# A change to a kernel

A Trainium2 kernel in raw Bass. Each change is traced through the code before it is run; then its result is given, and at the end why.

## The inputs

The reference program's inputs, by name, type and shape:

~~~text
x: float32 [2, 128, 256]
ctx_1024: float32 [2, 2048, 128]
mask_BxS2_bf1: bool [2, 2048]
L0_xattn_Wq: float32 [256, 2048]
L0_xattn_Wk: float32 [128, 1024]
L0_xattn_Wv: float32 [128, 1024]
L0_xattn_Wo: float32 [2048, 256]
L0_attn_W_in: float32 [256, 512]
L0_attn_conv_w: float32 [256, 256, 4]
L0_attn_conv_b: float32 [256]
L0_attn_W_x: float32 [256, 160]
L0_attn_W_dt: float32 [128, 256]
L0_attn_b_dt: float32 [256]
L0_attn_A_log: float32 [256, 16]
L0_attn_D: float32 [256]
L0_attn_W_out: float32 [256, 256]
L0_ffn_w1: float32 [1024, 256]
L0_ffn_w2: float32 [256, 1024]
L1_xattn_Wq: float32 [256, 256]
L1_xattn_bq: float32 [256]
L1_xattn_Wk: float32 [128, 256]
L1_xattn_bk: float32 [256]
L1_xattn_Wv: float32 [128, 256]
L1_xattn_bv: float32 [256]
L1_xattn_Wkv_dca: float32 [128, 512]
L1_xattn_bkv_dca: float32 [512]
L1_xattn_qn_w: float32 [16]
L1_xattn_qn_b: float32 [16]
L1_xattn_kn_w: float32 [16]
L1_xattn_kn_b: float32 [16]
L1_xattn_kn_dca_w: float32 [16]
L1_xattn_kn_dca_b: float32 [16]
L1_xattn_Wo: float32 [256, 256]
L1_xattn_bo: float32 [256]
L1_attn_qkv: float32 [256, 768]
L1_attn_o_proj: float32 [256, 256]
L1_attn_gamma: float32 [256]
L1_attn_beta: float32 [256]
L1_ffn_gate_W_packed: int32 [2048, 128]
L1_ffn_gate_scales: float32 [2048, 8]
L1_ffn_up_W_packed: int32 [2048, 128]
L1_ffn_up_scales: float32 [2048, 8]
L1_ffn_down_W_packed: int32 [256, 1024]
L1_ffn_down_scales: float32 [256, 64]
L2_xattn_Wq: float32 [256, 2048]
L2_xattn_Wk: float32 [128, 1024]
L2_xattn_Wv: float32 [128, 1024]
L2_xattn_Wo: float32 [2048, 256]
L2_attn_q_w: float32 [256, 256]
L2_attn_q_b: float32 [256]
L2_attn_k_w: float32 [256, 256]
L2_attn_k_b: float32 [256]
L2_attn_v_w: float32 [256, 256]
L2_attn_v_b: float32 [256]
L2_attn_o_w: float32 [256, 256]
L2_attn_o_b: float32 [256]
L2_attn_q_norm_gamma: float32 [16]
L2_attn_q_norm_beta: float32 [16]
L2_attn_k_norm_gamma: float32 [16]
L2_attn_k_norm_beta: float32 [16]
L2_ffn_norm_w: float32 [256]
L2_ffn_router_w: float32 [32, 256]
L2_ffn_w1: float32 [32, 256, 256]
L2_ffn_w2: float32 [32, 128, 256]
L2_ffn_sg: float32 [256, 256]
L2_ffn_su: float32 [256, 256]
L2_ffn_sd: float32 [256, 256]
L3_xattn_Wq: float32 [256, 2048]
L3_xattn_Wk: float32 [128, 1024]
L3_xattn_Wv: float32 [128, 1024]
L3_xattn_Wo: float32 [2048, 256]
L3_attn_in_proj_w: float32 [1288, 256]
L3_attn_out_proj_w: float32 [256, 512]
L3_attn_D: float32 [8]
L3_attn_dt_bias: float32 [8]
L3_attn_A_log: float32 [8]
L3_attn_bnorm_w: float32 [128]
L3_attn_cnorm_w: float32 [128]
L3_attn_ln_w: float32 [256]
L3_attn_ln_b: float32 [256]
L3_ffn_gate_w: float32 [8, 256]
L3_ffn_w13: float32 [8, 512, 256]
L3_ffn_w2: float32 [8, 256, 256]
L3_ffn_sw1: float32 [256, 256]
L3_ffn_sw2: float32 [256, 256]
L3_ffn_sw3: float32 [256, 256]
L3_ffn_expert_bias: float32 [8]
~~~

## The kernel

This version passes the check below. Parts that the changes do not touch are left out, as marked.

~~~python
from collections import namedtuple
from contextlib import ExitStack
import numpy as np
import concourse.bass as bass
from concourse import mybir
from concourse.alu_op_type import AluOpType as ALU
ACT = mybir.ActivationFunctionType
AX_X = mybir.AxisListType.X
F32 = mybir.dt.float32
BF16 = mybir.dt.bfloat16
F16 = mybir.dt.float16
I32 = mybir.dt.int32
U8 = mybir.dt.uint8
P = 128
B = 2
# ... lines 16 to 18 left out
CTX = 2048
CD = 128
KT = CTX // P
# ... lines 22 to 24 left out
RUN = tuple(range(12))
# ... lines 26 to 33 left out
class Chain:
    def __init__(self, eng, sem, start):
        self.eng, self.sem, self.n = eng, sem, start
    def __call__(self, ins):
        self.n += 1
        ins.then_inc(self.sem, 1)
        self.eng.wait_ge(self.sem, self.n)
class Shared:
    pass
def begin(nc, stack, dram):
    k = Shared()
    k.nc, k.dram = nc, dram
    def sb(name, shape, dt=F32):
        return stack.enter_context(nc.sbuf_tensor(name, shape, dt))
# ... lines 48 to 52 left out
    k.identh = sb("identh", [P, P], F16)
    k.ones = sb("ones", [P, P])
    k.zeros = sb("zeros", [P, 2 * D])
    k.zero = sb("zero", [P, 1])
# ... lines 57 to 64 left out
    k.ctx = sb("ctx", [P, 2, B * KT, CD], F16)
    k.ctxT = sb("ctxT", [P, 2, B, CTX], F16)
    k.arena = [sb(f"arena{i}", [P, ARENA]) for i in range(2)]
    k.ps = stack.enter_context(nc.psum_tensor("ps", [P, 8, 512], F32))
    k.psh = k.ps[:].rearrange("p a n -> p (a n)").bitcast(F16).rearrange("p (a n) -> p a n", a=8)
    k.psi = k.ps[:].rearrange("p a n -> p (a n)").bitcast(I32).rearrange("p (a n) -> p a n", a=8)
    k.g = semaphores(nc, stack, "g", "ctx_loaded ctxT_loaded ctx_high ctx_low x_loaded const_id const_zero const_ones const_copied "
                               "var_ready std_ready xn_ready xnT_psum xnT_ready dve_chain act_chain pool_chain "
                               "w_loaded0 w_loaded1 out_stored ln_chain "
                               "raw_loaded w_exp w_scaled w_bits w_coded w_turned codes_loaded")
    free = [i for i in range(256) if nc.free_contains(i)]
    k.turns = [range(max(free) + 1 - SEMS[0], max(free) + 1),
               range(max(free) + 1 - SEMS[0] - SEMS[1], max(free) + 1 - SEMS[0])]
    k.dve_n = k.act_n = k.pool_n = 0
    k.w_count = [0, 0]
# ... lines 80 to 85 left out
        last = nc.vector.bn_stats(k.stats[:, b, :], x[:, b, :])
    chain(last)
    for b in range(B):
        last = nc.vector.bn_aggr(k.mv[:, b, :], k.stats[:, b, :])
# ... lines 90 to 94 left out
        last = nc.vector.tensor_scalar(out[:, b, :], x[:, b, :], k.mv[:, b, 0:1], k.rstd[:, b:b + 1],
                                       ALU.subtract, ALU.mult)
    last.then_inc(g.xn_ready, 1)
    k.dve_n = chain.n
def ln_scalar(k, act, n):
    act.wait_ge(k.g.var_ready, n + 1)
    k.nc.scalar.activation(k.std[:], k.rstd[:], ACT.Sqrt, bias=k.zero[:]).then_inc(k.g.std_ready, 1)
def keep_busy(k, bank, count):
    for _ in range(count):
        k.nc.tensor.matmul(k.ps[:, bank, :], k.identh[:], k.ctxT[:, 0, 0, 0:512], start=True, stop=True)
def xT_tensor(k, pe, src, bank, n, cols=None):
    pe.wait_ge(k.g.xn_ready, n + 1)
    for c in range(DC):
        for b in range(B):
            part = src[:, b, c * P:(c + 1) * P] if cols is None else src[:, b, c:D:DC]
            last = k.nc.tensor.transpose(k.ps[:, bank, c * T + b * P:c * T + (b + 1) * P], part, k.ident[:])
    last.then_inc(k.g.xnT_psum, 1)
def xT_scalar(k, act, dst, bank):
    act.wait_ge(k.g.xnT_psum, k.xt + 1)
    k.nc.scalar.copy(dst.rearrange("p c t -> p (c t)"), k.ps[:, bank, :]).then_inc(k.g.xnT_ready, 1)
def load(k, sp, slot, names):
    sem = (k.g.w_loaded0, k.g.w_loaded1)[slot]
    at = 0
    for name in names:
        src = k.dram[name]
        n = src.shape[1]
        dst = k.arena[slot][:, at:at + n]
# ... lines 122 to 125 left out
        elif src.shape[0] == 8:
            for a in range(8):
                sp.dma_start(dst[16 * a:16 * a + 16, :], src[a].partition_broadcast(16)).then_inc(sem, 16)
                k.w_count[slot] += 16
        else:
            sp.dma_start(dst, src[0].partition_broadcast(P) if src.shape[0] == 1 else src).then_inc(sem, 16)
# ... lines 132 to 137 stand in the diff
        out.append(k.arena[slot][:, at:at + n])
        at += n
    return out
def wait_weights(k, eng, slot, loaded):
    eng.wait_ge((k.g.w_loaded0, k.g.w_loaded1)[slot], loaded)
def flat(ap):
    return ap.rearrange("p a b -> p (a b)")
def c3(ap, a):
# ... lines 146 to 151 stand in the diff
ASC = 16.0
DEEP = 5
BODY = 4
UNITS = 2 * BODY
PRIMED = 3
LASTI = XH // BODY - 1
def iterations(eng, body):
    body(0, True, False)
    with eng.Fori(1, LASTI) as i:
        body(i, False, False)
    body(LASTI, False, True)
def unit(i, u, final):
    return (i, u) if u < UNITS else None if final else (i + 1, u - UNITS)
def xattn_layer(k, name, slot, loaded, stage_loads):
    nc, g = k.nc, k.g
    n = k.ln
    ps = k.ps
    wdram = k.dram[f"{name}_w"]
    experts = {"L2_xattn": 0, "L3_xattn": 4}.get(name)
    if experts == 0:
        k.coded0 = k.stack.enter_context(nc.sbuf_tensor("coded0", [P, WE], BF16))
    with ExitStack() as stack:
# ... lines 174 to 193 stand in the diff
        tick = sb("tick", [P, 2])
        if experts is not None:
            weigh = Weigh(sb("round", [P, WE]), sb("exp", [P, FE // 2, WE // BLK]), sb("inv", [P, FE // 2, WE // BLK]))
        oT = sb("oT", [P, T])
        oh = sb("oh", [P, T])
        wq = [w[:, i, 0:2 * DC * HD].rearrange("p (h c d) -> p h c d", h=2, c=DC) for i in range(2)]
        wkT = [w[:, i, 512:640] for i in range(2)]
        wv = [w[:, i, 640:768] for i in range(2)]
        wo = [w[:, i, 768:768 + 2 * D].rearrange("p (h d) -> p h d", h=2) for i in range(2)]
        wq_sem = (s.wq0, s.wq1)
        wv_sem = (s.wv0, s.wv1)
        s_read = (s.s_read0, s.s_read1)
        t_hi = (s.t_hi0, s.t_hi1)
# ... lines 207 to 212 stand in the diff
            return None if u % 2 or (first and u == 0) else (i, u // 2 - 1) if u else (i - 1, BODY - 1)
        def projected(i, u, final):
            return None if final or u not in (2, 6) else (i + 1, u // 4)
        def split(i, u, final):
            return None if final or u not in (3, 7) else (i + 1, u // 4)
        with nc.Block() as block:
            @block.sync
            def _(sp):
                def load_q(i, j):
                    sp.dma_start(w[:, j, 0:640], wdram[2 * i + j, :, 0:640])\
                        .then_inc(wq_sem[j], 16)
                def load_v(i, j):
                    sp.dma_start(w[:, j, 640:GW], wdram[2 * i + j, :, 640:GW])\
                        .then_inc(wv_sem[j], 16)
                def turn_high(i, u, early):
                    sp.wait_ge(s.p_high, 2 * (UNITS * i + u) + 2)
                    if not early:
                        sp.wait_ge(s.mixed_hi, UNITS * i + u - 1)
                    sp.dma_start_transpose(pt[:, u % 2, 0, :, :], pp[:, u % 2, 0, :]).then_inc(t_hi[u % 2], 16)
                def turn_low(i, u, early):
                    sp.wait_ge(s.p_low, 2 * (UNITS * i + u) + 2)
# ... lines 234 to 245 stand in the diff
                        early = first and u < 2
                        if u == 0 and not final:
                            sp.wait_ge(s.qk_psum, 2 * i + 1)
                            load_q(i + 1, 0)
                        if u == 4 and not final:
                            sp.wait_ge(s.qk_psum, 2 * i + 2)
                            load_q(i + 1, 1)
                        if u == 3 and not first:
                            sp.wait_ge(s.out_done, BODY * i)
                            load_v(i, 1)
# ... lines 256 to 263 stand in the diff
                    body(i, i == 0, i == LASTI)
            @block.tensor
            def _(pe):
                nc.tensor.matmul(OUT, k.ident[:], k.zeros[:], start=True, stop=True, skip_group_check=True)
                keep_busy(k, 1, 4)
                xT_tensor(k, pe, k.xn, 0, n)
# ... lines 270 to 277 stand in the diff
                            last = nc.tensor.matmul(PREP[:, h * T:(h + 1) * T], wq[j][:, h, c, :], k.xnT[:, c, :],
                                                    start=(c == 0), stop=(c == DC - 1))
                    last.then_inc(s.qT_psum, 1)
                def qk_project(i, j):
                    pe.wait_ge(s.qT_ready, 2 * i + j + 1)
                    nc.tensor.matmul(PREP, wkT[j], qT[:].rearrange("p h t -> p (h t)"),
                                     start=True, stop=True).then_inc(s.qk_psum, 1)
                def scores(i, u, first):
                    h, b = u // 2, u % 2
                    pe.wait_ge(s.qk_ready, 2 * i + h // 2 + 1)
                    for at in range(4):
                        if at % 2 == 0 and not first:
                            pe.wait_ge(s_read[at // 2], UNITS * i + u)
                        for a, (qp, cp) in enumerate(PARTS):
                            last = nc.tensor.matmul(ps[:, at, :], qk[:, h // 2, qp, h % 2, b * P:(b + 1) * P],
                                                    k.ctxT[:, cp, b, at * 512:(at + 1) * 512],
                                                    start=(a == 0), stop=(a == len(PARTS) - 1))
                        if at % 2:
                            last.then_inc(s.s_ready, 1)
                def mix_high(i, u):
                    h, b = u // 2 % 2, u % 2
                    pe.wait_ge(t_hi[b], 16 * (BODY * i + u // 2) + 16)
                    for kt in range(KT):
                        for cp in range(2):
                            last = nc.tensor.matmul(O[h][:, b * P:(b + 1) * P], k.ctx[:, cp, b * KT + kt, :],
                                                    pt[:, b, 0, kt, :], start=(kt == 0 and cp == 0), stop=False,
                                                    skip_group_check=True)
                    last.then_inc(s.mixed_hi, 1)
                def mix_low(i, u):
                    h, b = u // 2 % 2, u % 2
                    pe.wait_ge(t_lo[b], 16 * (BODY * i + u // 2) + 16)
                    for kt in range(KT):
                        last = nc.tensor.matmul(O[h][:, b * P:(b + 1) * P], k.ctx[:, 0, b * KT + kt, :],
# ... lines 311 to 319 stand in the diff
                    pe.wait_ge(s.oh_ready, BODY * i + h + 1)
                    for b in range(B):
                        last = nc.tensor.matmul(OUT[:, b * D:(b + 1) * D], oh[:, b * P:(b + 1) * P],
                                                wo[h // 2][:, h % 2, :], start=False, stop=True,
                                                skip_group_check=True)
                    last.then_inc(s.out_done, 1)
                def body(i, first, final):
# ... lines 327 to 332 stand in the diff
                        if group:
                            q_project(*group, False)
# ... lines 335 to 358 stand in the diff
                def qk_high(i, j):
                    act.wait_ge(s.qk_psum, 2 * i + j + 1)
# ... lines 361 to 369 stand in the diff
                        act.wait_ge(s.r_ready, UNITS * i + u + 1)
                        if not early:
                            act.wait_ge(t_hi[u % 2], 16 * (BODY * i + u // 2))
                    nc.scalar.mul(pp[:, u % 2, 0, at], sm[:, u % 2, at], rr[:, u % 2:u % 2 + 1]).then_inc(s.p_high, 1)
                def mixed_copy(i, h):
                    act.wait_ge(s.mixed_lo, UNITS * i + 2 * h + 2)
                    nc.scalar.mul(oT[:], O[h % 2], 1.0 / XPUP).then_inc(s.oT_ready, 1)
                def values_copy(i, h, early):
                    act.wait_ge(s.oh_psum, BODY * i + h + 1)
                    if not early:
                        act.wait_ge(s.out_done, BODY * i + h)
                    nc.scalar.copy(oh[:], TAIL[h % 2]).then_inc(s.oh_ready, 1)
                def body(i, first, final):
                    for u in range(UNITS):
                        ahead, head = unit(i, u + 2, final), head_before(i, u, first)
                        group, parts = projected(i, u, final), split(i, u, final)
                        if ahead:
                            probs(*ahead)
                        if head:
                            mixed_copy(*head)
# ... lines 390 to 410 stand in the diff
            def _(pool):
                if experts is not None:
                    experts_pool(k, pool, weigh, experts)
# ... lines 414 to 420 stand in the diff
                nc.vector.tensor_scalar(anyone[:], anyone[:], XPUP, None, ALU.mult).then_inc(s.mask_ready, 1)
                dve.wait_ge(s.mask_ready, 3)
                def q_low(i, j):
                    dve.wait_ge(s.qk_high, 2 * i + j + 1)
                    nc.vector.scalar_tensor_tensor(qk[:, j, 1, :, :].rearrange("p h t -> p (h t)"), PREP, QUP,
                                                   qk[:, j, 0, :, :].rearrange("p h t -> p (h t)"),
                                                   ALU.mult, ALU.subtract).then_inc(s.qk_ready, 1)
                def maxima(i, u, half, early):
                    b = u % 2
# ... lines 430 to 452 stand in the diff
                    if half == 0 and not early:
                        dve.wait_ge(t_lo[u % 2], 16 * (BODY * i + u // 2))
                    nc.vector.scalar_tensor_tensor(pp[:, u % 2, 1, at], sm[:, u % 2, at], rr[:, u % 2:u % 2 + 1],
                                                   pp[:, u % 2, 0, at], ALU.mult, ALU.subtract).then_inc(s.p_low, 1)
                def body(i, first, final):
                    for u in range(UNITS):
                        ahead, after, parts = unit(i, u + 2, final), unit(i, u + 3, final), split(i, u, final)
                        if ahead:
                            invert(*ahead)
# ... lines 462 to 468 stand in the diff
                        if parts:
                            q_low(*parts)
                        if experts is not None and u == 0:
                            expert_exponents(k, dve, weigh, experts + i)
                        if experts is not None and u == 3:
                            expert_rounds(k, dve, weigh, experts + i)
                q_low(0, 0)
# ... lines 476 to 491 stand in the diff
                    iterations(dve, body)
# ... lines 493 to 498 stand in the diff
                                        k.x[:].rearrange("p b d -> p (b d)"), ALU.add).then_inc(g.dve_chain, 1)
                dve.wait_ge(g.dve_chain, k.dve_n)
    k.ln += 1
    k.xt += 1
MN, MK, MR = 16, 4, 128
# ... lines 504 to 517 left out
def mamba_layer(k, name, slot, loaded, stage_loads):
# ... lines 519 to 525 left out
    with ExitStack() as stack:
        def sb(nm, shape, dt=F32):
            return stack.enter_context(nc.sbuf_tensor(f"{name}_{nm}", shape, dt))
        s = semaphores(nc, stack, name, "a_capped pad_zero three_ready sel_ready xz_psum xc_ready conv_psum u_ready "
                 "dr_psum dr_ready bc_psum bc_split b_psum c_psum dz_psum dz_abs z_ready exp_ready log_ready a_exp a_ready "
                 "delta_ready dA_ready dBu_ready scan_done hc_ready y_psum gated out_psum", k.turns[slot])
# ... lines 532 to 543 left out
        A = sb("A", [P, DC, MN])
        unused = sb("unused", [P, 1])
        own = 34 * P
        dA = k.arena[slot][:, own:own + 3 * NHALF * T].rearrange("p (a n t) -> p a n t", a=3, n=NHALF)
        sel = k.arena[slot][0:COPIES, own + 3 * NHALF * T:own + 3 * NHALF * T + MN * P].bitcast(BF16)\
# ... lines 549 to 552 left out
        with nc.Block() as block:
# ... lines 554 to 568 left out
            def _(pe):
# ... lines 570 to 572 left out
                wait_weights(k, pe, slot, loaded)
# ... lines 574 to 602 left out
                def spread(bank, first, sem):
# ... lines 604 to 606 left out
                    last.then_inc(sem, 1)
# ... lines 608 to 640 left out
                for b in range(B):
                    nc.tensor.matmul(ps[:, 4 + b, 0:D], z[:, 1, b * P:(b + 1) * P], w_out[:, 1, :],
                                     start=False, stop=True, skip_group_check=True).then_inc(s.out_psum, 1)
            @block.scalar
            def _(act):
# ... lines 646 to 648 left out
                nc.scalar.activation(A[:], A[:], ACT.Exp, bias=k.zero[:]).then_inc(s.a_exp, 1)
                nc.scalar.activation(unused[:], k.zero[:], ACT.Silu, bias=k.zero[:])
                wait_weights(k, act, slot, loaded)
# ... lines 652 to 668 left out
                nc.scalar.copy(dr, ps[:, 3, 0:T]).then_inc(s.dr_ready, 1)
                nc.scalar.activation(unused[:], k.zero[:], ACT.Exp, bias=k.zero[:])
                act.wait_ge(s.dz_abs, 1)
                nc.scalar.activation(ze, za, ACT.Exp, bias=k.zero[:]).then_inc(s.exp_ready, 1)
# ... lines 673 to 677 left out
                for i, (half, c) in enumerate(units):
                    if i == 3:
                        act.wait_ge(s.scan_done, 1)
                    for q in range(NHALF):
                        at = half * NHALF + q
                        last = nc.scalar.activation(dA[:, i % 3, q, :], delta[:, c, :], ACT.Exp, bias=k.zero[:],
                                                    scale=A[:, c, at:at + 1])
                    last.then_inc(s.dA_ready, 1)
            @block.vector
            def _(dve):
                ln_vector(k, dve, k.x, k.xn, LN_EPS, n)
                chain = Chain(dve, g.dve_chain, k.dve_n)
                wait_weights(k, dve, slot, loaded)
# ... lines 691 to 773 left out
def bit_layer(k, name, slot, loaded, stage_loads):
# ... lines 775 to 778 left out
    with ExitStack() as stack:
        def sb(nm, shape, dt=F32):
            return stack.enter_context(nc.sbuf_tensor(f"{name}_{nm}", shape, dt))
# ... lines 782 to 796 left out
        with nc.Block() as block:
# ... lines 798 to 836 left out
            def _(act):
                ln_scalar(k, act, n)
                act.wait_ge(s.xqT_psum, 1)
                nc.scalar.copy(flat(xqT[:]), psb[:, 1, 0:DC * T]).then_inc(s.xqT_ready, 1)
# ... lines 841 to 847 left out
                for b in range(B):
                    act.wait_ge(s.hqT_psum, b + 1)
                    nc.scalar.copy(hqT[:, :, b * P:(b + 1) * P], c3(psb[:, 6 + b, 0:FH], FC)).then_inc(s.hqT_ready, 1)
            @block.vector
            def _(dve):
                wait_weights(k, dve, slot, loaded)
# ... lines 854 to 897 left out
def causal_layer(k, name, slot, loaded, stage_loads):
# ... lines 899 to 901 left out
    with ExitStack() as stack:
        def sb(nm, shape, dt=F32):
            return stack.enter_context(nc.sbuf_tensor(f"{name}_{nm}", shape, dt))
        s = semaphores(nc, stack, name, "y_ready yT_psum yT_ready q_psum q_ready v_psum v_ready s_psum m_ready p_exp "
# ... lines 906 to 913 left out
        mx = sb("mx", [P, B])
        rs = sb("rs", [P, B])
        with nc.Block() as block:
# ... lines 917 to 920 left out
            def _(pe):
# ... lines 922 to 928 left out
                wait_weights(k, pe, slot, loaded)
# ... lines 930 to 950 left out
                pe.wait_ge(s.p_ready, 1)
# ... lines 952 to 968 left out
            def _(act):
# ... lines 970 to 972 left out
                nc.scalar.copy(flat(yT[:]), ps[:, 0, :]).then_inc(s.yT_ready, 1)
                act.wait_ge(s.q_psum, 2)
                nc.scalar.copy(flat(qkT[:, 1, :, :]), ps[:, 2, :]).then_inc(s.q_ready, 1)
                act.wait_ge(s.v_psum, 1)
                nc.scalar.copy(flat(v[:]), ps[:, 3, :]).then_inc(s.v_ready, 1)
                act.wait_ge(s.m_ready, 1)
                for b in range(B):
                    last = nc.scalar.activation(p[:, b, :], p[:, b, :], ACT.Exp, bias=mx[:, b:b + 1],
                                                accum_out=rs[:, b:b + 1])
                last.then_inc(s.p_exp, 1)
                act.wait_ge(s.pT_psum, 1)
                nc.scalar.copy(flat(pT[:]), ps[:, 5, 0:T]).then_inc(s.pT_ready, 1)
                act.wait_ge(s.o_psum, 1)
                nc.scalar.copy(flat(oT[:]), ps[:, 6, :]).then_inc(s.o_ready, 1)
            @block.vector
            def _(dve):
# ... lines 989 to 993 left out
                wait_weights(k, dve, slot, loaded)
# ... lines 995 to 1004 left out
                nc.vector.tensor_reduce(mx[:], p[:], AX_X, ALU.max, negate=True).then_inc(s.m_ready, 1)
# ... lines 1006 to 1009 left out
                last.then_inc(s.p_ready, 1)
# ... lines 1011 to 1020 left out
def fp4_layer(k, name, slot, loaded, stage_loads):
# ... lines 1022 to 1029 left out
    with ExitStack() as stack:
        def sb(nm, shape, dt=F32):
            return stack.enter_context(nc.sbuf_tensor(f"{name}_{nm}", shape, dt))
        s = semaphores(nc, stack, name, "a_ready z_ready w_ready g_psum gelu_ready inter_ready out_psum", k.turns[slot])
# ... lines 1034 to 1039 left out
        with nc.Block() as block:
# ... lines 1041 to 1068 left out
            def _(act):
                ln_scalar(k, act, n)
                def spread(i):
                    act.wait_ge(s.a_ready, i + 1)
                    at, width = parts[i]
                    nc.scalar.mul(ints[:, at:at + width], ints[:, at:at + width], 4097.0).then_inc(s.z_ready, 1)
# ... lines 1075 to 1079 left out
                for q in range(NG):
# ... lines 1081 to 1083 left out
                    nc.scalar.activation(gelu[:, q % RING, :], ps[:, BANKS[q % RING], 0:T], ACT.Gelu_apprx_tanh,
                                         bias=k.zero[:], scale=FP4_UNIT).then_inc(s.gelu_ready, 1)
            @block.vector
            def _(dve):
# ... lines 1088 to 1098 left out
                def weights(i):
# ... lines 1100 to 1106 left out
                    if i == 0:
                        wait_weights(k, dve, slot, loaded)
# ... lines 1109 to 1139 left out
HS = 0.25
# ... lines 1141 to 1144 left out
def heads_layer(k, name, slot, loaded, stage_loads):
# ... lines 1146 to 1148 left out
    GROUPS = B * NH // 4
    with ExitStack() as stack:
        def sb(nm, shape, dt=F32):
            return stack.enter_context(nc.sbuf_tensor(f"{name}_{nm}", shape, dt))
# ... lines 1153 to 1163 left out
        mx = sb("mx", [P, GROUPS, 4])
        rs = sb("rs", [P, GROUPS, 4])
        o = sb("o", [P, B, NH, HW])
        oT = sb("oT", [P, DC, T])
        with nc.Block() as block:
# ... lines 1169 to 1172 left out
            def _(pe):
# ... lines 1174 to 1199 left out
                def scores(u):
                    b, c, half = u // 4, u // 2 % 2, u % 2
                    pe.wait_ge(s.qT_ready, b + 1)
                    pe.wait_ge(s.km_ready, 2 * b + half + 1)
                    if u >= 2:
                        pe.wait_ge(s.p_cent, u - 1)
                    nc.tensor.matmul(ps[:, 6 + u % 2, :], qT[:, b, c, :],
                                     km[:, b, c, 4 * half:4 * half + 4, :].rearrange("p h t -> p (h t)"),
                                     start=True, stop=True).then_inc(s.s_psum, 1)
# ... lines 1209 to 1246 left out
            def _(act):
# ... lines 1248 to 1269 left out
                for u in range(GROUPS):
                    act.wait_ge(s.p_cent, u + 1)
                    nc.scalar.activation(flat(p[:, u % 2, :, :]), flat(p[:, u % 2, :, :]), ACT.Exp, bias=k.zero[:],
                                         scale=HS).then_inc(s.p_exp, 1)
# ... lines 1274 to 1371 left out
def moe_layer(k, name, slot, loaded, stage_loads):
# ... lines 1373 to 1375 left out
    wdram = k.dram[f"{name}_experts"]
    with ExitStack() as stack:
        def sb(nm, shape, dt=F32):
            return stack.enter_context(nc.sbuf_tensor(f"{name}_{nm}", shape, dt))
# ... lines 1380 to 1390 left out
        mx = sb("mx", [P, B])
# ... lines 1392 to 1597 left out
def fine_xattn_layer(k, name, slot, loaded, stage_loads):
# ... lines 1599 to 1605 left out
    GROUPS = B * KT // FGR
    UN = NH * B
    wkv_h, bkv_h = (w.rearrange("p (h e) -> p h e", h=NH) for w in (wkv, bkv))
    with ExitStack() as stack:
        def sb(nm, shape, dt=F32):
            return stack.enter_context(nc.sbuf_tensor(f"{name}_{nm}", shape, dt))
# ... lines 1612 to 1623 left out
        sm = sb("sm", [P, 2, CTX])
        pp = sb("pp", [P, 2, 2, CTX], F16)
        pt = sb("pt", [P, 2, 2, KT, P], F16)
        bias = scr[:, 0:CTX // 2].bitcast(BF16)
        onesh = sb("onesh", [2, P], F16)
        mx = sb("mx", [P, 2, 2])
        tick = sb("tick", [P, 2])
        nm = sb("nm", [P, 2])
        rs = sb("rs", [P, 2])
        raw = sb("raw", [P, 2])
        rr = sb("rr", [P, 2])
# ... lines 1635 to 1665 left out
        O = [ps[:, 4 + c % 2, c // 2 * T:(c // 2 + 1) * T] for c in range(4)]
        KEYS = [ps[:, 4 + i, :].rearrange("p (c t) -> p c t", c=DC) for i in range(2)]
        OUT = ps[:, 7, :]
        with nc.Block() as block:
# ... lines 1670 to 1709 left out
            def _(pe):
# ... lines 1711 to 1784 left out
                def scores(u):
                    h, b = u // 2, u % 2
                    pe.wait_ge(s.qm_ready, h + 1)
                    for at in range(4):
                        if at % 2 == 0 and u:
                            pe.wait_ge(s_read[at // 2], u)
                        for a, (qp, kp) in enumerate(PARTS):
                            last = nc.tensor.matmul(ps[:, at, :], qm[:, h % 4, qp, b * P:(b + 1) * P],
                                                    knT[:, kp, h // 8, b, at * 512:(at + 1) * 512],
                                                    start=(a == 0), stop=(a == len(PARTS) - 1))
                        if at % 2:
                            last.then_inc(s.s_ready, 1)
# ... lines 1797 to 1856 left out
            def _(act):
# ... lines 1858 to 1907 left out
                def probs(u):
                    act.wait_ge(s.m_ready, u + 1)
                    nc.scalar.activation(sm[:, u % 2, :], sm[:, u % 2, :], ACT.Exp, bias=nm[:, u % 2:u % 2 + 1],
                                         scale=HS, accum_out=rs[:, u % 2:u % 2 + 1]).then_inc(s.p_ready, 1)
                def p_high(u):
# ... lines 1913 to 1943 left out
            def _(dve):
# ... lines 1945 to 1978 left out
                def scale(gi):
# ... lines 1980 to 2075 left out
                def maximum(u):
                    dve.wait_ge(s.s_read0, u + 1)
                    dve.wait_ge(s.s_read1, u + 1)
                    nc.vector.scalar_tensor_tensor(nm[:, u % 2:u % 2 + 1], mx[:, u % 2, 0:1], mx[:, u % 2, 1:2],
                                                   negs[:], ALU.max, ALU.mult).then_inc(s.m_ready, 1)
# ... lines 2081 to 2086 left out
                def p_low(u):
                    for half in range(2):
# ... lines 2089 to 2092 left out
                        nc.vector.scalar_tensor_tensor(pp[:, u % 2, 1, at], sm[:, u % 2, at], rr[:, u % 2:u % 2 + 1],
                                                       pp[:, u % 2, 0, at], ALU.mult, ALU.subtract)\
                            .then_inc(s.p_low, 1)
# ... lines 2096 to 2135 left out
def ssd_layer(k, name, slot, loaded, stage_loads):
# ... lines 2137 to 2140 left out
    with ExitStack() as stack:
        def sb(nm, shape, dt=F32):
            return stack.enter_context(nc.sbuf_tensor(f"{name}_{nm}", shape, dt))
# ... lines 2144 to 2157 left out
        A = sb("A", [P, SH])
# ... lines 2159 to 2166 left out
        with nc.Block() as block:
# ... lines 2168 to 2172 left out
            def _(pe):
# ... lines 2174 to 2181 left out
                wait_weights(k, pe, slot, loaded)
# ... lines 2183 to 2216 left out
                for b in range(B):
                    pe.wait_ge(s.m_ready, b + 1)
# ... lines 2219 to 2237 left out
            def _(act):
                ln_scalar(k, act, n)
                ln_scalar(k, act, n + 1)
                wait_weights(k, act, slot, loaded)
                nc.scalar.activation(A[:], a_log, ACT.Exp, bias=k.zero[:]).then_inc(s.a_exp, 1)
                act.wait_ge(s.uT_psum, 1)
                nc.scalar.copy(flat(uT[:]), ps[:, 0, :]).then_inc(s.uT_ready, 1)
                act.wait_ge(s.ms_ready, 1)
                nc.scalar.activation(ms[:], ms[:], ACT.Sqrt, bias=k.zero[:]).then_inc(s.rms_ready, 1)
                act.wait_ge(s.dt_abs, 1)
                nc.scalar.activation(te[:], ta[:], ACT.Exp, bias=k.zero[:]).then_inc(s.dt_exp, 1)
                act.wait_ge(s.dt_exp, 1)
                nc.scalar.activation(tl[:], te[:], ACT.Ln, bias=k.ones[:, 0:1]).then_inc(s.dt_log, 1)
                for b in range(B):
                    act.wait_ge(s.zx_psum, b + 1)
                    nc.scalar.activation(sz[:, b, :], ps[:, 3 + b, :], ACT.Silu, bias=k.zero[:]).then_inc(s.z_ready, 1)
                    nc.scalar.copy(xv[:, b, :], ps[:, 5 + b, :]).then_inc(s.x_ready, 1)
                act.wait_ge(s.bcT_psum, 1)
                nc.scalar.copy(bcT[:].rearrange("p b j t -> p (b j t)"), ps[:, 7, :]).then_inc(s.bcT_ready, 1)
                for b in range(B):
                    act.wait_ge(s.l_ready, 2 + b)
                    nc.scalar.activation(lm[:, b, :, :], lm[:, b, :, :], ACT.Exp, bias=k.zero[:]).then_inc(s.l_exp, 1)
                for b in range(B):
                    act.wait_ge(s.yT_psum, b + 1)
                    nc.scalar.copy(yT[:, :, b * P:(b + 1) * P], c3(ps[:, 3 + b, :], SI // P)).then_inc(s.yT_ready, 1)
            @block.vector
            def _(dve):
# ... lines 2265 to 2269 left out
                wait_weights(k, dve, slot, loaded)
# ... lines 2271 to 2318 left out
                for b in range(B):
                    dve.wait_ge(s.l_exp, b + 1)
                    nc.vector.tensor_tensor(lm[:, b, :, :], lm[:, b, :, :],
                                            gm[:, b:b + 1, :].broadcast_to([P, SH, P]), ALU.mult).then_inc(s.m_ready, 1)
# ... lines 2323 to 2338 left out
SPARE, RAW_MIDDLE, RAW_LAST, TURNED = 10752, 4096, 4608, 2048
# ... lines 2340 to 2356 left out
    at = SPARE + (e - 1 if e < 4 else e - 4) * WE // 2
    return k.arena[k.even if e < 4 else k.odd][:, at:at + WE // 2].bitcast(BF16)
def load_experts(k, sp, first, last):
    for e in range(first, last + 1):
        sp.dma_start(raw_expert(k, e), k.dram["L3_ffn_experts"][:, e * WE:(e + 1) * WE]).then_inc(k.g.raw_loaded, 16)
# ... lines 2362 to 2380 left out
    half = WE // 2
# ... lines 2382 to 2416 left out
def fp8_layer(k, name, slot, loaded, stage_loads):
# ... lines 2418 to 2421 left out
    with ExitStack() as stack:
        def sb(nm, shape, dt=F32):
            return stack.enter_context(nc.sbuf_tensor(f"{name}_{nm}", shape, dt))
        s = semaphores(nc, stack, name, "l_psum l_sig m_ready diag_ready sgu_psum ssilu sh_ready shT_psum shT_ready "
# ... lines 2426 to 2459 left out
        with nc.Block() as block:
# ... lines 2461 to 2464 left out
            def _(pool):
                pool.wait_ge(s.m_ready, 1)
# ... lines 2467 to 2473 left out
            def _(pe):
# ... lines 2475 to 2477 left out
                wait_weights(k, pe, slot, loaded)
# ... lines 2479 to 2559 left out
            def _(act):
# ... lines 2561 to 2563 left out
                nc.scalar.activation(sc[:].rearrange("p b e -> p (b e)"), ps[:, 1, 0:B * FE], ACT.Sigmoid,
                                     bias=k.zero[:]).then_inc(s.l_sig, 1)
                act.wait_ge(s.sgu_psum, 1)
                nc.scalar.activation(flat(silu[:, 0, :, :]), ps[:, 4, :], ACT.Silu, bias=k.zero[:]).then_inc(s.ssilu, 1)
                def copy_piece(i):
                    act.wait_ge(s.pieces, i + 1)
                    nc.scalar.copy(piece_to(i), piece_bank(i)).then_inc(s.pieces_act, 1)
# ... lines 2571 to 2579 left out
                nc.scalar.copy(flat(hT[:]), ps[:, 7, :]).then_inc(s.shT_ready, 1)
# ... lines 2581 to 2590 left out
            def _(dve):
# ... lines 2592 to 2594 left out
                wait_weights(k, dve, slot, loaded)
# ... lines 2596 to 2632 left out
                nc.vector.tensor_tensor(m[:, 0, :, :], gt[:], cum[:], ALU.add).then_inc(s.m_ready, 1)
                dve.wait_ge(s.m_ready, 1)
# ... lines 2635 to 2681 left out
LAYERS = {
# ... lines 2683 to 2695 left out
def setup_block(k, first_loads):
    nc, g = k.nc, k.g
    raw = k.arena[1][:, 0:2 * B * CTX].rearrange("p (a n) -> p a n", a=2)
    with nc.Block() as block:
        @block.sync
        def _(sp):
            sp.dma_start(k.x[:].rearrange("p b d -> p (b d)"), k.dram["x"]).then_inc(g.x_loaded, 16)
            sp.dma_start(raw[:, 0, :], k.dram["ctxT"]).then_inc(g.ctxT_loaded, 16)
            sp.dma_start(raw[:, 1, :], k.dram["ctx"]).then_inc(g.ctx_loaded, 16)
            first_loads(sp)
            sp.wait_ge(g.x_loaded, 16)
        split = ((k.ctxT[:].rearrange("p s b k -> p s (b k)"), g.ctxT_loaded),
                 (k.ctx[:].rearrange("p s t f -> p s (t f)"), g.ctx_loaded))
        @block.scalar
        def _(act):
            for j, (parts, landed) in enumerate(split):
                act.wait_ge(landed, 16)
                for half in range(2):
                    at = slice(half * CTX, (half + 1) * CTX)
                    nc.scalar.copy(parts[:, 0, at], raw[:, j, at]).then_inc(g.ctx_high, 1)
        @block.vector
        def _(dve):
            for j, (parts, _) in enumerate(split):
                for half in range(2):
                    at = slice(half * CTX, (half + 1) * CTX)
                    dve.wait_ge(g.ctx_high, 2 * j + half + 1)
                    nc.vector.tensor_tensor(parts[:, 1, at], raw[:, j, at], parts[:, 0, at], ALU.subtract)\
                        .then_inc(g.ctx_low, 1)
        @block.gpsimd
        def _(pool):
            nc.gpsimd.memset(k.ident[:], 0.0).then_inc(g.const_zero, 1)
            nc.gpsimd.memset(k.zero[:], 0.0).then_inc(g.const_zero, 1)
# ... lines 2728 to 2736 left out
            nc.gpsimd.tensor_copy(k.identh[:], k.ident[:]).then_inc(g.const_copied, 1)
# ... lines 2738 to 2756 left out
def perceiver_kernel(nc, dram, out):
    with ExitStack() as stack:
        k = begin(nc, stack, dram)
        k.stack = stack
        plan = [LAYERS[i] for i in RUN]
        def loads_for(at):
            def issue(sp):
                if at >= 2:
# ... lines 2765 to 2770 stand in the diff
                    load_experts(k, sp, 4, 7)
            return issue
        k.odd = [name for _, name, _ in plan].index("L3_ffn") % 2
        k.even = 1 - k.odd
        setup_block(k, loads_for(0))
        for at, (build, name, _) in enumerate(plan):
            loaded = k.w_count[at % 2]
            build(k, name, at % 2, loaded, loads_for(at + 1))
# ... lines 2779 to 2792 left out
def lay_out(a):
    d = {}
    d["x"] = a["x"].transpose(1, 0, 2).reshape(P, -1)
    d["ctx"] = a["ctx_1024"].reshape(B * KT, P, CD).transpose(1, 0, 2).reshape(P, -1)
    d["ctxT"] = a["ctx_1024"].transpose(2, 0, 1).reshape(CD, -1)
    d["mask"] = a["mask_BxS2_bf1"].astype(np.uint8).reshape(-1)
# ... lines 2799 to 2841 left out
def kernel(**inputs):
# ... lines 2843 to 2846 left out
    arrays, dram = {}, {}
    for n, a in laid.items():
        a = np.ascontiguousarray(a)
        arrays[f"in_{n}"] = a
        dram[n] = nc.dram_tensor(f"in_{n}", a.shape, mybir.dt.from_np(a.dtype), kind="ExternalInput").ap()
# ... lines 2852 to 2855 left out
~~~

## The check

Each version is built for the chip and then run in the instruction-level simulator with its race detector on. The run must end, and the outputs must be finite and agree with the reference within bounds. A version can fail by a data race, a semaphore race, a deadlock, NaN or inf, wrong values, a read of memory that it has not written, or a refusal by the build. The simulator fills memory that was never written with NaN and refuses most reads of bytes that still belong to an earlier tile.

## Change 1, to the kernel above

~~~diff
--- before.py
+++ after.py
@@ -132,6 +132,13 @@
             k.w_count[slot] += 16
         at += n
     assert at <= ARENA, at
+def load_first_heads(k, sp, slot, name):
+    sem = (k.g.w_loaded0, k.g.w_loaded1)[slot]
+    for j in range(2):
+        sp.dma_start(k.arena[slot][:, j * GW:(j + 1) * GW], k.dram[f"{name}_w"][j]).then_inc(sem, 16)
+    sp.dma_start(k.arena[slot][:, MASK_AT:MASK_AT + B * CTX // 4].bitcast(U8), k.dram["mask"].partition_broadcast(P))\
+        .then_inc(sem, 16)
+    k.w_count[slot] += 48
 def pieces(k, slot, sizes):
     at, out = 0, []
     for n in sizes:
@@ -146,6 +153,7 @@
     return ap.rearrange("p (a b) -> p a b", a=a)
 XH, XG, HD = 16, 8, 128
 GW = 2 * DC * HD + HD + HD + 2 * D
+MASK_AT = 2 * GW + 2 * CTX
 XS = float(1.0 / np.sqrt(np.float32(HD)))
 QUP, PUP = 64.0, 1024.0
 XPUP = 16384.0
@@ -174,20 +182,20 @@
         def sb(nm, shape, dt=F32):
             return stack.enter_context(nc.sbuf_tensor(f"{name}_{nm}", shape, dt))
         s = semaphores(nc, stack, name, "wq0 wq1 wv0 wv1 out_done qT_psum qT_ready qk_psum qk_high qk_ready s_ready "
-                 "s_read0 s_read1 m_ready p_ready r_raw r_ready p_high p_low t_hi0 t_hi1 t_lo0 t_lo1 mixed_hi mixed_lo "
-                 "oT_ready oh_psum oh_ready mask_in mask_ready", k.turns[slot])
+                 "s_read0 s_read1 p_ready r_raw r_ready p_high p_low t_hi0 t_hi1 t_lo0 t_lo1 mixed_hi mixed_lo "
+                 "oT_ready oh_psum oh_ready mask_ready last_psum last_hi last_lo0 last_lo1", k.turns[slot])
         w = k.arena[slot][:, 0:2 * GW].rearrange("p (a n) -> p a n", a=2)
         bias = sb("bias", [P, B, CTX], BF16)
         anyone = sb("anyone", [P, B])
         sm = sb("sm", [P, 2, CTX])
-        mask8 = sm[:, 0, 0:B * CTX // 4].bitcast(U8).rearrange("p (b k) -> p b k", b=B)
+        mask8 = k.arena[slot][:, MASK_AT:MASK_AT + B * CTX // 4].bitcast(U8).rearrange("p (b k) -> p b k", b=B)
         pp = k.arena[slot][:, 2 * GW + 2 * CTX:2 * GW + 4 * CTX].bitcast(F16).rearrange("p (s a n) -> p s a n", s=2, a=2)
         pt = k.arena[slot][:, 2 * GW:2 * GW + 2 * CTX].bitcast(F16)\
             .rearrange("p (s a t q) -> p s a t q", s=2, t=KT, a=2)
         qT = sb("qT", [P, 2, T])
         qk = sb("qk", [P, 2, 2, 2, T], F16)
         mx = sb("mx", [P, 2, 2])
-        nm = sb("nm", [P, 2])
+        unused = sb("unused", [P, 1])
         rs = sb("rs", [P, 2])
         raw = sb("raw", [P, 2])
         rr = sb("rr", [P, 2])
@@ -207,6 +215,7 @@
         t_lo = (s.t_lo0, s.t_lo1)
         O = [ps[:, 4 + h, 0:T] for h in range(2)]
         TAIL = [ps[:, 4 + h, T:2 * T] for h in range(2)]
+        TURNED = [k.psh[:, at, :].rearrange("p (t q) -> p t q", q=P) for at in range(4)]
         PREP = ps[:, 6, :]
         OUT = ps[:, 7, :]
         def head_before(i, u, first):
@@ -234,12 +243,6 @@
                     if not early:
                         sp.wait_ge(s.mixed_lo, UNITS * i + u - 1)
                     sp.dma_start_transpose(pt[:, u % 2, 1, :, :], pp[:, u % 2, 1, :]).then_inc(t_lo[u % 2], 16)
-                sp.dma_start(mask8.rearrange("p b k -> p (b k)"),
-                             k.dram["mask"].partition_broadcast(P)).then_inc(s.mask_in, 16)
-                for j in range(2):
-                    sp.dma_start(w[:, j, 0:640], wdram[j, :, 0:640]).then_inc(wq_sem[j], 16)
-                for j in range(2):
-                    sp.dma_start(w[:, j, 640:GW], wdram[j, :, 640:GW]).then_inc(wv_sem[j], 16)
                 stage_loads(sp)
                 def body(i, first, final):
                     for u in range(UNITS):
@@ -256,8 +259,9 @@
                         if u == 7 and not final:
                             sp.wait_ge(s.out_done, BODY * i + 2)
                             load_v(i + 1, 0)
-                        turn_high(i, u, early)
-                        turn_low(i, u, early)
+                        if not (final and u == UNITS - 1):
+                            turn_high(i, u, early)
+                            turn_low(i, u, early)
                         if experts == 0 and u == 5 and i < 2:
                             load_experts(k, sp, 2 + i, 2 + i)
                 for i in range(XH // BODY):
@@ -270,8 +274,11 @@
                 keep_busy(k, 1, 5)
                 pe.wait_ge(g.xnT_ready, k.xt + 1)
                 def q_project(i, j, first):
-                    pe.wait_ge(wq_sem[j], 16 * i + 16)
-                    if not first:
+                    if first:
+                        wait_weights(k, pe, slot, loaded)
+                    else:
+                        pe.wait_ge(wq_sem[j], 16 * i)
+                    if not (first and j == 0):
                         pe.wait_ge(s.qk_ready, 2 * i + j)
                     for h in range(2):
                         for c in range(DC):
@@ -311,9 +318,30 @@
                                                 pt[:, b, 1, kt, :], start=False, stop=(kt == KT - 1),
                                                 skip_group_check=True)
                     last.then_inc(s.mixed_lo, 1)
-                def tail_values(i, h):
-                    if h % 2 == 0:
-                        pe.wait_ge(wv_sem[h // 2], 16 * i + 16)
+                def turn_last(part):
+                    done = (s.p_high, s.p_low)[part]
+                    for half in range(2):
+                        pe.wait_ge(done, 2 * XH * B - 1 + half)
+                        for t in range(KT // 2):
+                            at = (half * KT // 2 + t) * P
+                            last = nc.tensor.transpose(TURNED[2 * part + half][:, t, :],
+                                                       pp[:, 1, part, at:at + P], k.identh[:])
+                        last.then_inc(s.last_psum, 1)
+                def mix_last(part):
+                    for half in range(2):
+                        if part:
+                            pe.wait_ge((s.last_lo0, s.last_lo1)[half], 1)
+                        else:
+                            pe.wait_ge(s.last_hi, half + 1)
+                        for kt in range(half * KT // 2, (half + 1) * KT // 2):
+                            for cp in range(2 - part):
+                                last = nc.tensor.matmul(O[1][:, P:2 * P], k.ctx[:, cp, KT + kt, :], pt[:, 1, part, kt, :],
+                                                        start=(kt == 0 and cp == 0 and part == 0),
+                                                        stop=(kt == KT - 1 and part == 1), skip_group_check=True)
+                    last.then_inc((s.mixed_hi, s.mixed_lo)[part], 1)
+                def tail_values(i, h, first):
+                    if h % 2 == 0 and not first:
+                        pe.wait_ge(wv_sem[h // 2], 16 * i)
                     pe.wait_ge(s.oT_ready, BODY * i + h + 1)
                     nc.tensor.matmul(TAIL[h % 2], wv[h // 2], oT[:], start=True, stop=True).then_inc(s.oh_psum, 1)
                 def tail_out(i, h):
@@ -327,6 +355,9 @@
                     for u in range(UNITS):
                         ahead, group, head = unit(i, u + 3, final), projected(i, u, final), head_before(i, u, first)
                         mixed = head_before(i, u - 1, first)
+                        if final and u == UNITS - 1:
+                            tail_out(*mixed)
+                            break
                         mix_high(i, u)
                         if mixed:
                             tail_out(*mixed)
@@ -335,24 +366,32 @@
                         if ahead:
                             scores(*ahead, False)
                         if head:
-                            tail_values(*head)
+                            tail_values(*head, first)
+                        if final and u == UNITS - 2:
+                            turn_last(0)
                         mix_low(i, u)
                         if group:
                             qk_project(*group)
                 q_project(0, 0, True)
+                keep_busy(k, 1, 2)
                 qk_project(0, 0)
+                keep_busy(k, 1, 7)
                 scores(0, 0, True)
-                q_project(0, 1, False)
+                scores(0, 1, False)
+                q_project(0, 1, True)
+                scores(0, 2, False)
                 qk_project(0, 1)
-                scores(0, 1, False)
-                scores(0, 2, False)
                 iterations(pe, body)
-                tail_values(LASTI, BODY - 1)
+                turn_last(1)
+                mix_last(0)
+                mix_last(1)
+                tail_values(LASTI, BODY - 1, False)
                 tail_out(LASTI, BODY - 1)
             @block.scalar
             def _(act):
                 ln_scalar(k, act, n)
                 xT_scalar(k, act, k.xnT, 0)
+                nc.scalar.activation(unused[:], k.zero[:], ACT.Exp, bias=k.zero[:])
                 def q_copy(i, j):
                     act.wait_ge(s.qT_psum, 2 * i + j + 1)
                     nc.scalar.copy(qT[:].rearrange("p h t -> p (h t)"), PREP).then_inc(s.qT_ready, 1)
@@ -361,9 +400,13 @@
                     nc.scalar.mul(qk[:, j, 0, :, :].rearrange("p h t -> p (h t)"), PREP, QUP)\
                         .then_inc(s.qk_high, 1)
                 def probs(i, u):
-                    act.wait_ge(s.m_ready, UNITS * i + u + 1)
-                    nc.scalar.activation(sm[:, u % 2, :], sm[:, u % 2, :], ACT.Exp, bias=nm[:, u % 2:u % 2 + 1],
-                                         scale=XS / QUP, accum_out=rs[:, u % 2:u % 2 + 1]).then_inc(s.p_ready, 1)
+                    act.wait_ge(s.s_read1, UNITS * i + u + 1)
+                    nc.scalar.activation(sm[:, u % 2, :], sm[:, u % 2, :], ACT.Exp, bias=mx[:, u % 2, 1:2],
+                                         scale=-1.0, accum_out=rs[:, u % 2:u % 2 + 1]).then_inc(s.p_ready, 1)
+                def weight(i, u):
+                    act.wait_ge(s.r_raw, UNITS * i + u + 1)
+                    nc.scalar.mul(rr[:, u % 2:u % 2 + 1], raw[:, u % 2:u % 2 + 1], anyone[:, u % 2:u % 2 + 1])\
+                        .then_inc(s.r_ready, 1)
                 def p_high(i, u, half, early):
                     at = slice(half * CTX // 2, (half + 1) * CTX // 2)
                     if half == 0:
@@ -390,21 +433,34 @@
                         if parts:
                             qk_high(*parts)
                         if ahead:
+                            weight(*ahead)
                             p_high(*ahead, 0, False)
                             p_high(*ahead, 1, False)
                         if group:
                             q_copy(*group)
                         if head:
                             values_copy(*head, first and u == 2)
+                def last_copy(part, half):
+                    act.wait_ge(s.last_psum, 2 * part + half + 1)
+                    act.wait_ge((s.mixed_hi, s.mixed_lo)[part], XH * B - 2)
+                    nc.scalar.copy(pt[:, 1, part, half * KT // 2:(half + 1) * KT // 2, :], TURNED[2 * part + half])\
+                        .then_inc((s.last_hi, s.last_lo1)[part], 1)
                 q_copy(0, 0)
                 qk_high(0, 0)
-                q_copy(0, 1)
-                qk_high(0, 1)
+                act.wait_ge(s.mask_ready, 3)
                 for u in range(2):
                     probs(0, u)
+                    if u:
+                        qk_high(0, 1)
+                    weight(0, u)
                     p_high(0, u, 0, True)
                     p_high(0, u, 1, True)
+                    if u == 0:
+                        q_copy(0, 1)
                 iterations(act, body)
+                last_copy(0, 0)
+                last_copy(0, 1)
+                last_copy(1, 1)
                 mixed_copy(LASTI, BODY - 1)
                 values_copy(LASTI, BODY - 1, False)
             @block.gpsimd
@@ -414,7 +470,7 @@
             @block.vector
             def _(dve):
                 ln_vector(k, dve, k.x, k.xn, LN_EPS, n)
-                dve.wait_ge(s.mask_in, 16)
+                wait_weights(k, dve, slot, loaded)
                 nc.vector.tensor_scalar(bias[:], mask8, -NEG, NEG, ALU.mult, ALU.add).then_inc(s.mask_ready, 1)
                 nc.vector.tensor_reduce(anyone[:], mask8, AX_X, ALU.max).then_inc(s.mask_ready, 1)
                 dve.wait_ge(s.mask_ready, 2)
@@ -430,23 +486,18 @@
                     dve.wait_ge(s.s_ready, 2 * (UNITS * i + u) + half + 1)
                     if half == 0 and not early:
                         dve.wait_ge(s.p_low, 2 * (UNITS * i + u - 1))
+                    if half:
+                        dve.wait_ge(s.s_read0, UNITS * i + u + 1)
                     nc.vector.memset(tick[:, half:half + 1], 0.0)
                     nc.vector.tensor_tensor_reduce(
                         sm[:, u % 2, half * 1024:(half + 1) * 1024],
                         ps[:, 2 * half:2 * half + 2, :].rearrange("p a n -> p (a n)"),
-                        bias[:, b, half * 1024:(half + 1) * 1024], 1.0, -3.0e38, ALU.add, ALU.max,
+                        bias[:, b, half * 1024:(half + 1) * 1024], -XS / QUP,
+                        mx[:, u % 2, 0:1] if half else 3.0e38, ALU.add, ALU.min,
                         mx[:, u % 2, half:half + 1]).then_inc(s_read[half], 1)
-                def maximum(i, u):
-                    dve.wait_ge(s.s_read0, UNITS * i + u + 1)
-                    dve.wait_ge(s.s_read1, UNITS * i + u + 1)
-                    nc.vector.tensor_scalar(nm[:, u % 2:u % 2 + 1], mx[:, u % 2, 0:1], mx[:, u % 2, 1:2],
-                                            -XS / QUP, ALU.max, ALU.mult).then_inc(s.m_ready, 1)
                 def invert(i, u):
                     dve.wait_ge(s.p_ready, UNITS * i + u + 1)
                     nc.vector.reciprocal(raw[:, u % 2:u % 2 + 1], rs[:, u % 2:u % 2 + 1]).then_inc(s.r_raw, 1)
-                    dve.wait_ge(s.r_raw, UNITS * i + u + 1)
-                    nc.vector.tensor_scalar(rr[:, u % 2:u % 2 + 1], raw[:, u % 2:u % 2 + 1],
-                                            anyone[:, u % 2:u % 2 + 1], None, ALU.mult).then_inc(s.r_ready, 1)
                 def p_low(i, u, half, early):
                     at = slice(half * CTX // 2, (half + 1) * CTX // 2)
                     dve.wait_ge(s.p_high, 2 * (UNITS * i + u) + half + 1)
@@ -462,7 +513,6 @@
                         if after:
                             maxima(*after, 0, False)
                             maxima(*after, 1, False)
-                            maximum(*after)
                         if ahead:
                             p_low(*ahead, 0, False)
                             p_low(*ahead, 1, False)
@@ -476,16 +526,13 @@
                 for u in range(2):
                     maxima(0, u, 0, True)
                     maxima(0, u, 1, True)
-                    maximum(0, u)
-                    if u == 0:
-                        q_low(0, 1)
                 invert(0, 0)
                 p_low(0, 0, 0, True)
                 p_low(0, 0, 1, True)
                 maxima(0, 2, 0, False)
                 maxima(0, 2, 1, False)
-                maximum(0, 2)
                 invert(0, 1)
+                q_low(0, 1)
                 p_low(0, 1, 0, True)
                 p_low(0, 1, 1, True)
                 if experts is None:
@@ -493,6 +540,9 @@
                 else:
                     for i in range(LASTI + 1):
                         body(i, i == 0, i == LASTI)
+                dve.wait_ge(s.last_psum, 3)
+                dve.wait_ge(s.mixed_lo, XH * B - 2)
+                nc.vector.tensor_copy(pt[:, 1, 1, 0:KT // 2, :], TURNED[2]).then_inc(s.last_lo0, 1)
                 dve.wait_ge(s.out_done, XH)
                 k.dve_n += 1
                 nc.vector.tensor_tensor(k.x[:].rearrange("p b d -> p (b d)"), OUT,
@@ -2765,6 +2815,8 @@
                     sp.sem_clear(k.turns[at % 2])
                 if at < len(plan) and plan[at][2]:
                     load(k, sp, at % 2, plan[at][2])
+                if at < len(plan) and plan[at][0] is xattn_layer:
+                    load_first_heads(k, sp, at % 2, plan[at][1])
                 if at < len(plan) and plan[at][1] == "L2_xattn":
                     load_experts(k, sp, 0, 1)
                 if at < len(plan) and plan[at][1] == "L2_ffn":
~~~

### Trace

1. Hunks in order.
- `load_first_heads`: two head groups and the mask into `k.arena[slot]`, 48 on `w_loaded`. `MASK_AT` = 2*GW + 2*CTX.
- Semaphores: minus `m_ready`, `mask_in`; plus `last_psum`, `last_hi`, `last_lo0`, `last_lo1`. `mask8` moves to the arena; `nm` gives way to `unused`.
- `TURNED`: F16 views of PSUM banks 0 to 3.
- sync: own first loads removed, last unit's DMA transposes skipped.
- tensor: weight waits shifted, `turn_last`, `mix_last`, prologue reordered.
- scalar: Exp warm-up, new `probs` operands, `weight`, `last_copy`, reordered prologue.
- vector: scaled negative minimum, `maximum` gone, `rr` moved to ACT, one low-half copy.
- kernel: `load_first_heads` called for `xattn_layer`.

2. Early load. With DC = 2, D = 256, GW = 512+128+128+512 = 1280. Groups land at 0:1280 and 1280:2560, exactly `w[:, j, :]`. The mask takes 1024 fp32 columns at 6656:7680, 4096 bytes = B*CTX. Loads for layer at+1 are issued in layer at, into the slot last used by layer at-1, whose block has ended. Setup's `raw` is in arena 1, while layer 0 uses arena 0. `loaded` is read after the earlier `stage_loads` has added 48. Whether a hidden layer scribbles on the other arena is in lines left out.

3. Does `mask8` collide with `pp`? `pp` starts at 6656, and `pp[:, 0, 0, :]` is 2048 F16 = the same 4096 bytes. The first writer is `p_high(0, 0, 0, True)` on ACT. Ahead of it stands `act.wait_ge(s.mask_ready, 3)`. The third increment comes from the multiply of `anyone`, issued after `dve.wait_ge(s.mask_ready, 2)`, so both reads of `mask8` are complete. `p_low` writes `pp[:, 0, 1]`, other bytes.

4. Shifted counts. `wq_sem[j]` no longer gets 16 for group 0. `load_q(1, 0)` brings 16, and `q_project(1, 0)` waits `16 * i` = 16. At i = 3 both are 48. `wv0`: `load_v(1, 0)` at u = 7 of i = 0 gives 16; `tail_values(1, 0)` waits 16. `wv1`: `load_v(1, 1)` at i = 1, u = 3; `tail_values(1, 2)` at u = 6 waits 16. In the first body the waits are skipped, covered by `wait_weights` in `q_project(0, 0, True)`. Head (0,3) in body 1 is odd, no wait needed.

5. Prologue, looking for a cycle. PE: q_project(0,0), qk_project(0,0), scores 0, scores 1 (s_read >= 1), q_project(0,1), scores 2 (s_read >= 2), qk_project(0,1). ACT: q_copy, qk_high, probs 0, weight 0, p_high 0, q_copy(0,1), probs 1, qk_high(0,1), weight 1, p_high 1. DVE: q_low(0,0), maxima 0 and 1, invert 0, p_low 0, maxima 2, invert 1, q_low(0,1), p_low 1. Scores 2 need only maxima 1, which need scores 1. invert 1 needs probs 1, which needs q_copy(0,1), which needs q_project(0,1), placed before scores 2. qk_high(0,1) needs qk_project(0,1), after scores 2. weight 1 needs `r_raw` 2, given before q_low(0,1). The chain runs through.

6. PREP and `qT` here. q_project(0,1) waits `qk_ready` >= 1, so both readers of bank 6 are finished. q_copy(0,1) waits `qT_psum` 2, issued behind qk_project(0,0) on PE, whose matmuls complete in program order. qk_project(0,1) waits `qT_ready` 2. `keep_busy` writes bank 1 ahead of scores on the same engine.

7. Values of the softmax. sm = -(s + bias)*XS/QUP, and the minimum over it is minus the scaled maximum. Half 1 seeds from `mx[:, u % 2, 0:1]`, guarded by `dve.wait_ge(s.s_read0, UNITS * i + u + 1)`. Exp(-1*sm + mx[1]) = exp(scaled - max), the old expression. A pointer as the seed of `tensor_tensor_reduce` is a new operand form. The engine takes [P, 1] scalars generally, though the Trainium skill does not say for this instruction. One tensor input is PSUM and the other SBUF, as permitted.

8. Is anything stranded by removing `maximum`? `probs` now waits `s_read1` = u+1; half 1 waited on `s_read0`, so both halves of `sm` and `mx` are covered. Overwriting `mx` or `sm` for unit u+2 waits `p_low` >= 2*(u+1), meaning unit u is finished, with its probs behind it.

9. `rr` across engines. `weight(u+2)` overwrites `rr[:, u % 2]`, read by DVE's `p_low(u)`. It waits `r_raw` u+3. Before invert(u+2), DVE ran maxima(u+2), with `p_low` >= 2*(u+1), proving unit u done by semaphore. `raw`: invert(u+2) waits for probs(u+2), behind p_high(u), which waited `r_ready` of weight(u). `anyone` is final at `mask_ready` 3. ACT multiplying by a [P,1] operand is the existing `p_high` form.

10. Last unit, number 31, buffer 1. PE at i=3, u=6: mix_high(30), tail_out(3,1) earlier, tail_values(3,2), then turn_last(0) waiting `p_high` 63 and 64. ACT issues p_high(31) at u=5, needing `t_hi[1]` >= 240; odd units 1 to 29 give 15*16 = 240. invert(31) is at DVE's u=5. No dependence on later PE work. mix_low(30) waits 256, sixteen even units. At u=7 tail_out(3,2) waits values_copy(3,2), issued at ACT's u=6. Then break.

11. Do the transposes hit live scores? p_high(31) follows s_read1 of unit 31, so banks 0 to 3 are drained. Each `TURNED` bank holds 8*128 F16 = 2 KiB; input, identity and output are F16. Unit-step even runs satisfy the 2-byte transpose rule. ACT copies bank 0 only after last_psum 1, while PE has moved to bank 1. DVE reads bank 2 at 3, ACT bank 3 at 4: distinct banks.

12. Overwriting `pt[:, 1]`: its previous reader is unit 29, with mixed_hi 30 and mixed_lo 30 = XH*B-2. Both are waited. ACT runs copies (0,0), (0,1), (1,1), while turn_last(1) precedes mix_last, so last_psum 4 arrives without needing the copies. `mix_last(0)` sees last_hi 1 and 2; `mix_last(1)` sees last_lo0 and last_lo1. Destination O[1], columns P:2P, ctx index KT+kt: same as mix_high(3,7). Start occurs once; b=0 of that bank has finished, so clearing bits harms nothing. mixed_lo reaches 32, the value mixed_copy(3,3) wants.

13. Resources. Semaphores go from 30 to 32 in this layer. `SEMS` stands in omitted lines; mamba has 29, and larger layers may set the bound. SBUF shrinks by a few bytes. Local `TURNED` shadows the module constant only within this function, whose printed lines use the list.

14. Weighing. No printed line yields a fault. Residual doubt lies in the pointer seed, the hidden `SEMS`, and hidden use of the opposite arena. The riskiest new access is the mask under `pp`, closed by `act.wait_ge(s.mask_ready, 3)`; the ACT-side `rr` is closed by the `p_low` wait in `maxima`. The forecast is a pass.

Verdict before the run: it passes the check (chance of passing: 77 in 100).

### Result

The version passed the check. It also gave the right result on a Trainium2 chip.

## Why change 1 passed

A near version failed with a semaphore race:

~~~text
SemaphoreRace: PE (I-2113) waits for semaphore $253 L0_xattn_last_lo >= 1, which can be met by DVE (I-2999) (incremented it to 1) and also by Activation (I-2486) (incremented it to 2): on hardware the wait may pass after either.
~~~

From that version to this one:

~~~diff
--- before.py
+++ after.py
@@ -184,5 +184,5 @@
         s = semaphores(nc, stack, name, "wq0 wq1 wv0 wv1 out_done qT_psum qT_ready qk_psum qk_high qk_ready s_ready "
                  "s_read0 s_read1 p_ready r_raw r_ready p_high p_low t_hi0 t_hi1 t_lo0 t_lo1 mixed_hi mixed_lo "
-                 "oT_ready oh_psum oh_ready mask_ready last_psum last_hi last_lo", k.turns[slot])
+                 "oT_ready oh_psum oh_ready mask_ready last_psum last_hi last_lo0 last_lo1", k.turns[slot])
         w = k.arena[slot][:, 0:2 * GW].rearrange("p (a n) -> p a n", a=2)
         bias = sb("bias", [P, B, CTX], BF16)
@@ -330,5 +330,8 @@
                 def mix_last(part):
                     for half in range(2):
-                        pe.wait_ge((s.last_hi, s.last_lo)[part], half + 1)
+                        if part:
+                            pe.wait_ge((s.last_lo0, s.last_lo1)[half], 1)
+                        else:
+                            pe.wait_ge(s.last_hi, half + 1)
                         for kt in range(half * KT // 2, (half + 1) * KT // 2):
                             for cp in range(2 - part):
@@ -442,5 +445,5 @@
                     act.wait_ge((s.mixed_hi, s.mixed_lo)[part], XH * B - 2)
                     nc.scalar.copy(pt[:, 1, part, half * KT // 2:(half + 1) * KT // 2, :], TURNED[2 * part + half])\
-                        .then_inc((s.last_hi, s.last_lo)[part], 1)
+                        .then_inc((s.last_hi, s.last_lo1)[part], 1)
                 q_copy(0, 0)
                 qk_high(0, 0)
@@ -540,5 +543,5 @@
                 dve.wait_ge(s.last_psum, 3)
                 dve.wait_ge(s.mixed_lo, XH * B - 2)
-                nc.vector.tensor_copy(pt[:, 1, 1, 0:KT // 2, :], TURNED[2]).then_inc(s.last_lo, 1)
+                nc.vector.tensor_copy(pt[:, 1, 1, 0:KT // 2, :], TURNED[2]).then_inc(s.last_lo0, 1)
                 dve.wait_ge(s.out_done, XH)
                 k.dve_n += 1
~~~

The easiest place to break is the low half of the last unit, which two engines copy from PSUM. DVE writes `pt[:, 1, 1, 0:KT // 2, :]` from `TURNED[2]` after `last_psum` 3. ACT writes the other eight blocks from `TURNED[3]` after `last_psum` 4. Nothing orders one copy's completion against the other's.

The near version counted both on `last_lo`. PE's first low wait, `last_lo >= 1`, was meant for DVE's half, but ACT's increment could meet it as well. The message names that pair, DVE (I-2999) and Activation (I-2486). Had ACT finished first, PE could have read DVE's half while it still held unit 29's data (not run). The deciding rule comes from the message: a wait that either of two increments can meet, with no order between them, proves neither.

Here each copy has its own semaphore, and `pe.wait_ge((s.last_lo0, s.last_lo1)[half], 1)` names the producer of the half about to be read. `last_hi` may remain a count, because ACT alone increments it, in queue order. The overwrite of `pt` is held by the waits for `XH * B - 2` = 30 on `mixed_hi` and `mixed_lo`, so unit 29 has been mixed. The mask under `pp` is protected by `act.wait_ge(s.mask_ready, 3)`.

The trace in hindsight. The forecast was right. Step 12 decided it, by matching `last_lo0` and `last_lo1` to the two low copies and the value 30 to unit 29. It did not say why two semaphores are used: DVE and ACT both produce low halves, and on a shared count the wait for 1 would be ambiguous. So the main risk was closed by its line but not by its reason.

Recounted: 30 and 32 semaphores, 29 in mamba, waits 63 and 64, 240, 256, and `mixed_lo` 32 all hold.

Steps 2 and 13 rested partly on left-out lines (use of the other arena, `SEMS`), and step 7 left the pointer seed open. The simulator pass and the right result on the chip settle these for this kernel.

To carry over. When a change splits the producers of one buffer between two engines, check that each consumer wait names a semaphore which only the engine that wrote that part, or one that has waited for that part before its increment, can raise to the awaited value, or that it waits for the total of both engines' increments, or that the other engine's increments are ordered after the wait or after the increments it counts.
